# A change to a kernel

A Trainium2 kernel in Tile. Each change is traced through the code before it is run; then its result is given, and at the end why.

## The inputs

From the reference program:

~~~python
kernel_name = 'mk_seq_postln_d1_jaxref_r2_810fc7'
_drawn_inputs = setup_inputs
def setup_inputs(seed: int=0):
    np.random.seed(seed)
    _w = jnp.asarray
    def _L0_attn_setup():
        import jax, jax.numpy as jnp
        import numpy as np
        NUM_HEADS = 16
        key = jax.random.key(seed)
        kx, kq, kk, kv = jax.random.split(key, 4)
        N, S, D = (2, 2048, 512)
        scale = 1.0 / np.sqrt(D)
        x = jax.random.normal(kx, (N, S, D), dtype=jnp.float32)
        Wq = jax.random.normal(kq, (D, D), dtype=jnp.float32) * scale
        Wk = jax.random.normal(kk, (D, D), dtype=jnp.float32) * scale
        Wv = jax.random.normal(kv, (D, D), dtype=jnp.float32) * scale
        return {'x': x, 'Wq': Wq, 'Wk': Wk, 'Wv': Wv}
    _L0_attn_in = _L0_attn_setup()
    def _L0_ffn_setup():
        import jax, jax.numpy as jnp
        import numpy as np
        MAX_VAL = 100.0
        key = jax.random.key(seed)
        k1, k2, k3 = jax.random.split(key, 3)
        B, S, D_IN, D_OUT = (4, 4096, 512, 512)
        x = jax.random.normal(k1, (B, S, D_IN), dtype=jnp.float32)
        weights = jax.random.normal(k2, (D_OUT, D_IN), dtype=jnp.float32)
        scale = jnp.ones((D_OUT,), dtype=jnp.float32)
        bias = jax.random.normal(k3, (D_OUT,), dtype=jnp.float32)
        return {'x': x, 'weights': weights, 'scale': scale, 'bias': bias}
    _L0_ffn_in = _L0_ffn_setup()
    _d = {'L0_attn_x': _L0_attn_in['x'], 'L0_attn_Wq': _L0_attn_in['Wq'], 'L0_attn_Wk': _L0_attn_in['Wk'], 'L0_attn_Wv': _L0_attn_in['Wv'], 'L0_ffn_weights': _L0_ffn_in['weights'], 'L0_ffn_scale': _L0_ffn_in['scale'], 'L0_ffn_bias': _L0_ffn_in['bias']}
    _x0 = _d['L0_attn_x']
    _d['L0_attn_x'] = jax.random.normal(jax.random.fold_in(jax.random.key(seed), 1), (4, 2048, 512), dtype=_x0.dtype)
    del _x0
    return _d
def setup_inputs(seed=0):
    import zlib
    import numpy as np
    out = dict(_drawn_inputs(seed))
    spreads = {'L0_ffn_scale': (1.0, 0.2)}
    factors = {}
    for name, (base, spread) in spreads.items():
        noise = np.random.default_rng([zlib.crc32(name.encode()), seed]).standard_normal(out[name].shape)
        drawn = base * np.exp(spread * noise) if base else spread * noise
        out[name] = jnp.asarray(drawn.astype(out[name].dtype))
    for name, factor in factors.items():
        out[name] = (out[name] * factor).astype(out[name].dtype)
    return out
~~~

## The kernel

This version passes the check below.

~~~python
import math
from collections import defaultdict
from contextlib import ExitStack
import concourse.bass as bass
import concourse.tile as tile
from concourse import mybir
from concourse.bass import ds, ts
from concourse.masks import make_identity
from concourse._compat import with_exitstack
F32 = mybir.dt.float32
BF16 = mybir.dt.bfloat16
AF = mybir.ActivationFunctionType
ALU = mybir.AluOpType
AX = mybir.AxisListType
PSUM = bass.MemoryType.PSUM
@with_exitstack
def kernel_body(
    ctx: ExitStack,
    tc: tile.TileContext,
    x: bass.AP,
    wq: bass.AP,
    wk: bass.AP,
    wv: bass.AP,
    w_ffn: bass.AP,
    ffn_scale: bass.AP,
    ffn_bias: bass.AP,
    out: bass.AP,
):
    nc = tc.nc
    B, S, D = x.shape
    P = 128
    H = 16
    HD = D // H
    HG = 4
    NG = H // HG
    DC = D // P
    QB = 512
    NQB = S // QB
    NTQ = QB // P
    NT = S // P
    NKB = S // QB
    EPS = 1e-5
    MAX_VAL = 100.0
    SM_SCALE = 1.0 / math.sqrt(HD)
    STEPS = NQB * NT
    LEAD = NT + 2
    ctx.enter_context(tc.manual_schedule())
    const = ctx.enter_context(tc.tile_pool(name="const", bufs=1))
    xpool = ctx.enter_context(tc.tile_pool(name="xpool", bufs=NQB))
    stage = ctx.enter_context(tc.tile_pool(name="stage", bufs=4))
    xtpool = ctx.enter_context(tc.tile_pool(name="xtpool", bufs=NQB))
    kpool = ctx.enter_context(tc.tile_pool(name="kpool", bufs=2))
    qpool = ctx.enter_context(tc.tile_pool(name="qpool", bufs=3))
    vpool = ctx.enter_context(tc.tile_pool(name="vpool", bufs=2))
    ppool = ctx.enter_context(tc.tile_pool(name="ppool", bufs=3))
    apool = ctx.enter_context(tc.tile_pool(name="apool", bufs=2))
    work = ctx.enter_context(tc.tile_pool(name="work", bufs=2))
    once = ctx.enter_context(tc.tile_pool(name="once", bufs=1))
    small = ctx.enter_context(tc.tile_pool(name="small", bufs=2))
    psum = ctx.enter_context(tc.tile_pool(name="psum", bufs=1, space=PSUM))
    ps = psum.tile([P, 8, QB], F32, name="ps")
    SINGLE, SUMS = 6, 7
    free = list(range(7))
    def pairs(s):
        return [2 * ((s + i) % 3) for i in range(3)]
    def begin_step(s):
        X, Y, Z = pairs(s)
        free[:] = [Z, Z + 1, SINGLE, X, X + 1, Y, Y + 1]
    def bank(cols=QB):
        i = free.pop(0)
        free.append(i)
        return ps[:, i, :cols]
    def bank3(a, b):
        return bank(a * b).rearrange("p (a b) -> p a b", a=a)
    ident = const.tile([P, P], F32, name="ident")
    make_identity(nc, ident)
    ident_bf = const.tile([P, P], BF16, name="ident_bf")
    nc.vector.tensor_copy(ident_bf, ident)
    ones_bf = const.tile([P, P], BF16, name="ones_bf")
    nc.vector.memset(ones_bf, 1.0)
    ones = const.tile([P, HD], F32, name="ones")
    nc.vector.memset(ones, 1.0)
    power = const.tile([P, NTQ], F32, name="power")
    nc.vector.memset(power, -0.5)
    split = [const.tile([P, NTQ, HG, HD], BF16, name=f"split{i}") for i in range(2)]
    for t in split:
        nc.gpsimd.memset(t, 0.0)
    def load_weight(w, name):
        raw = xpool.tile([P, DC, D], F32, tag="xg", name=f"raw_{name}")
        nc.scalar.dma_start(out=raw, in_=w.rearrange("(c p) i -> p c i", p=P))
        return raw
    def transpose_weight(raw, name):
        wt = const.tile([P, DC, D], F32, name=f"{name}T")
        for ic in range(DC):
            pt = bank3(DC, P)
            for oc in range(DC):
                nc.tensor.transpose(pt[:, oc, :], raw[:, oc, ts(ic, P)], ident)
            nc.scalar.copy(wt[:, ic, :].rearrange("p (c o) -> p c o", c=DC), pt)
        return wt
    raws = {n: load_weight(w, n) for n, w in (("wk", wk), ("wq", wq), ("wv", wv), ("ws", w_ffn))}
    scale_t = const.tile([P, DC], F32, name="scale_t")
    nc.sync.dma_start(out=scale_t, in_=ffn_scale.rearrange("(c p) -> p c", p=P))
    bias_bc = const.tile([P, D], F32, name="bias_bc")
    nc.sync.dma_start(out=bias_bc, in_=ffn_bias.partition_broadcast(P))
    wkT = transpose_weight(raws["wk"], "wk")
    wqT = transpose_weight(raws["wq"], "wq")
    wvT = transpose_weight(raws["wv"], "wv")
    ws = raws["ws"]
    nc.vector.tensor_scalar(ws, ws, 0.0, 2.0, ALU.is_ge, ALU.mult)
    for oc in range(DC):
        nc.vector.tensor_scalar(
            ws[:, oc, :], ws[:, oc, :], 1.0, scale_t[:, oc : oc + 1], ALU.subtract, ALU.mult
        )
    wsT = transpose_weight(ws, "ws")
    xT = {}
    xg = {}
    kT = {}
    qT = {}
    vv = {}
    negm = {}
    parts = {}
    acc = {}
    outs = {}
    def transpose_x(b, g, j):
        if j == 0:
            xT[b, g] = xtpool.tile([P, DC, QB], F32, tag="xT", name=f"xT_{b}_{g}")
        xs = stage.tile([P, D], F32, tag="xs", name="xs")
        nc.sync.dma_start(out=xs, in_=x[b, ds(g * QB + j * P, P), :])
        pt = bank3(DC, P)
        for c in range(DC):
            nc.tensor.transpose(pt[:, c, :], xs[:, ts(c, P)], ident)
        nc.scalar.copy(xT[b, g][:, :, ts(j, P)], pt)
    def load_x(b, g):
        xg[b, g] = xpool.tile([P, NTQ, D], F32, tag="xg", name=f"x_{b}_{g}")
        nc.sync.dma_start(
            out=xg[b, g], in_=x[b, ds(g * QB, QB), :].rearrange("(j p) d -> p j d", p=P)
        )
    def piece(lhs, rhs, dst):
        pp = bank(P)
        for c in range(DC):
            nc.tensor.matmul(
                pp, lhsT=lhs(c), rhs=rhs(c), start=(c == 0), stop=(c == DC - 1)
            )
        nc.scalar.copy(dst, pp)
    def tokens(n, t):
        return lambda c: xT[n // NG, t // NTQ][:, c, ts(t % NTQ, P)]
    def weights(wT, n):
        return lambda c: wT[:, c, ts(n % NG, P)]
    def project_k(n, t):
        if n not in kT:
            kT[n] = kpool.tile([P, S], F32, tag="kT", name="kT")
        piece(weights(wkT, n), tokens(n, t), kT[n][:, ts(t, P)])
    def project_q(n, t):
        qb, j = divmod(t, NTQ)
        if (n, qb) not in qT:
            qT[n, qb] = qpool.tile([P, QB], F32, tag="qT", name="qT")
        piece(weights(wqT, n), tokens(n, t), qT[n, qb][:, ts(j, P)])
    def project_v(n, t):
        if n not in vv:
            vv[n] = vpool.tile([P, NT, P], F32, tag="vv", name="vv")
        piece(tokens(n, t), weights(wvT, n), vv[n][:, t, :])
    def max_unit(s, n, qb, u):
        qc, kb = divmod(u, NKB)
        if u == 0:
            parts[n, qb] = small.tile([P, NTQ, HG, NKB], F32, tag="part", name="part")
        part = parts[n, qb]
        banks = free[:HG]
        for h in range(HG):
            rows = slice(h * HD, (h + 1) * HD)
            nc.tensor.matmul(
                ps[:, banks[h], :], lhsT=qT[n, qb][rows, ts(qc, P)], rhs=kT[n][rows, ts(kb, QB)],
                start=True, stop=True,
            )
        X, Y, Z = pairs(s)
        left = [i for i in (Y, Y + 1, Z, Z + 1, X, X + 1, SINGLE) if i in banks]
        while left:
            i = left.pop(0)
            h, k = banks.index(i), 1
            if left and i % 2 == 0 and left[0] == i + 1 and banks[h + 1 : h + 2] == [i + 1]:
                left.pop(0)
                k = 2
            nc.vector.tensor_reduce(
                part[:, qc, h : h + k, kb], ps[:, i : i + k, :], AX.X, ALU.max, negate=True
            )
    def max_parts(n, qb):
        part = parts.pop((n, qb))
        nm = ps[:, SINGLE, : NTQ * HG].rearrange("p (q h) -> p q h", h=HG)
        sp = split[qb % 2]
        nc.vector.tensor_reduce(nm, part, AX.X, ALU.min)
        for t in range(3):
            nc.vector.tensor_copy(sp[:, :, :, t], nm)
            if t < 2:
                nc.vector.tensor_tensor(nm, nm, sp[:, :, :, t], ALU.subtract)
    def max_rows(n, qb):
        sp = split[qb % 2]
        pt = bank(QB // 2).bitcast(BF16)
        for qc in range(NTQ):
            nc.tensor.transpose(
                pt[:, ts(qc, P)], sp[:, qc, :, :].rearrange("p h d -> p (h d)"), ident_bf
            )
        negm[n, qb] = small.tile([P, QB], BF16, tag="negm", name="negm")
        nc.vector.tensor_copy(negm[n, qb], pt)
    def scores(s, n, qb, kc):
        X, Y, Z = pairs(s)
        banks = [ps[:, i, :] for i in (X, X + 1, Y, Y + 1)]
        for h in range(HG):
            rows = slice(h * HD, (h + 1) * HD)
            nc.tensor.matmul(
                banks[h], lhsT=ones_bf[rows, :], rhs=negm[n, qb][rows, :],
                start=True, stop=False,
            )
        for h in range(HG):
            rows = slice(h * HD, (h + 1) * HD)
            nc.tensor.matmul(
                banks[h], lhsT=kT[n][rows, ts(kc, P)], rhs=qT[n, qb][rows, :],
                start=False, stop=True,
            )
        p = ppool.tile([P, HG, QB], F32, tag="p", name="p")
        for h, i in ((0, X), (2, Y)):
            nc.scalar.activation(p[:, h : h + 2, :], ps[:, i : i + 2, :], AF.Exp, scale=SM_SCALE)
        return p
    def weighted(n, qb, kc, p, before):
        po = ps[:, SUMS, :]
        for h in range(HG):
            cols = slice(h * HD, (h + 1) * HD)
            nc.tensor.matmul(
                po[cols, :], lhsT=vv[n][:, kc, cols], rhs=p[:, h, :],
                start=(kc == 0), stop=(kc == NT - 1),
            )
        if kc == 1:
            acc[n, qb] = apool.tile([P, HG, QB], F32, tag="acc", name="acc")
        if kc > 0:
            a = acc[n, qb]
            nc.gpsimd.tensor_tensor(a, before if kc == 1 else a, p, ALU.add)
        if kc == NT - 1:
            oT = once.tile([P, QB], F32, tag="oT", name="oT")
            nc.scalar.copy(oT, po)
            outs[n, qb] = oT
    def denominators(n, qb):
        a = acc.pop((n, qb))
        pd = bank()
        for h in range(HG):
            nc.tensor.matmul(
                pd[h * HD : (h + 1) * HD, :], lhsT=ones, rhs=a[:, h, :],
                start=True, stop=True,
            )
        nc.vector.reciprocal(pd, pd)
        o = once.tile([P, QB], F32, tag="o", name="o")
        nc.vector.tensor_tensor(o, outs.pop((n, qb)), pd, ALU.mult)
        outs[n, qb] = o
    def add_attention(n, qb):
        b, g = divmod(n, NG)
        o = outs.pop((n, qb))
        pt = bank3(NTQ, P)
        for t in range(NTQ):
            nc.tensor.transpose(pt[:, t, :], o[:, ts(t, P)], ident)
        cols = xg[b, qb][:, :, ts(g, P)]
        nc.vector.tensor_tensor(cols, cols, pt, ALU.add)
    class Finish:
        def __init__(self, b, g):
            self.b, self.g = b, g
            self.mv, self.rs, self.nb, self.nT = {}, {}, {}, {}
        def row(self, j):
            return xg[self.b, self.g][:, j, :]
        def stats(self, i, j):
            if j == 0:
                self.mv[i] = small.tile([P, NTQ, 2], F32, tag=f"mv{i}", name="mv")
            st = small.tile([P, 6], F32, tag="st", name="st")
            nc.vector.bn_stats(st, self.row(j))
            nc.vector.bn_aggr(self.mv[i][:, j, :], st)
        def rstd(self, i):
            ve = small.tile([P, NTQ], F32, tag="ve", name="ve")
            nc.vector.tensor_scalar(ve, self.mv[i][:, :, 1], EPS, None, ALU.add)
            self.rs[i] = small.tile([P, NTQ], F32, tag=f"rs{i}", name="rs")
            nc.gpsimd.tensor_tensor(self.rs[i], ve, power, ALU.pow)
        def shift(self, i):
            self.nb[i] = small.tile([P, NTQ], F32, tag=f"nb{i}", name="nb")
            nc.vector.scalar_tensor_tensor(
                self.nb[i], self.mv[i][:, :, 0], -1.0, self.rs[i], ALU.mult, ALU.mult
            )
        def norm(self, i, j):
            nc.scalar.activation(
                self.row(j), self.row(j), AF.Identity,
                bias=self.nb[i][:, j : j + 1], scale=self.rs[i][:, j : j + 1],
            )
        def turn(self, j):
            pt = bank3(DC, P)
            for c in range(DC):
                nc.tensor.transpose(pt[:, c, :], self.row(j)[:, ts(c, P)], ident)
            self.nT[j] = work.tile([P, DC, P], F32, tag="nT", name="nT")
            nc.scalar.copy(self.nT[j], pt)
        def ffn(self, j, half):
            cols = ts(half, D // 2)
            py = bank(D // 2)
            for c in range(DC):
                nc.tensor.matmul(
                    py, lhsT=self.nT[j][:, c, :], rhs=wsT[:, c, cols],
                    start=(c == 0), stop=(c == DC - 1),
                )
            nc.vector.tensor_tensor(py, py, bias_bc[:, cols], ALU.add)
            nc.vector.tensor_scalar(py, py, MAX_VAL, -MAX_VAL, ALU.min, ALU.max)
            dst = self.row(j)[:, cols]
            nc.vector.tensor_tensor(dst, dst, py, ALU.add)
        def store(self):
            nc.sync.dma_start(
                out=out[self.b, ds(self.g * QB, QB), :].rearrange("(j p) d -> p j d", p=P),
                in_=xg[self.b, self.g],
            )
    N = B * NG
    total = N * STEPS
    beside, behind = defaultdict(list), defaultdict(list)
    load = defaultdict(float)
    def at(step, f, *args, cost=0.0):
        (beside if cost else behind)[step].append(lambda: f(*args))
        load[step] += cost
    def between(first, last, f, *args, cost):
        step = min(range(first, last + 1), key=lambda s: (load[s], s))
        at(step, f, *args, cost=cost)
    for n in range(N):
        b, g = divmod(n, NG)
        s0 = n * STEPS
        for qb in range(NQB):
            first = s0 + NT * qb
            at(first - 3, max_parts, n, qb)
            at(first - 1, max_rows, n, qb, cost=0.3)
            last = first + NT - 1
            at(last + 3, denominators, n, qb, cost=1.0)
            at(last + 4, add_attention, n, qb, cost=0.6)
            if g == NG - 1:
                f = Finish(b, qb)
                for j in range(NTQ):
                    at(last + 5 + j, f.stats, 1, j)
                at(last + 8, f.rstd, 1)
                at(last + 10, f.shift, 1)
                for j in range(NTQ):
                    at(last + 10 + 3 * j, f.norm, 1, j)
                    at(last + 12 + 3 * j, f.turn, j, cost=0.5)
                    at(last + 13 + 3 * j, f.ffn, j, 0, cost=1.7)
                    at(last + 14 + 3 * j, f.ffn, j, 1, cost=1.7)
                    at(last + 14 + 3 * j, f.stats, 2, j)
                at(last + 24, f.rstd, 2)
                at(last + 26, f.shift, 2)
                for j in range(NTQ):
                    at(last + 26 + j, f.norm, 2, j)
                at(last + 29, f.store)
    for n in range(N):
        b, g = divmod(n, NG)
        s0 = n * STEPS
        ready = [s0 - STEPS + 1] * NQB
        if g == 0:
            for i in range(NQB):
                at(s0 + 16 * i - 2, load_x, b, i)
                start = s0 - STEPS + (2, 10, 20, 31)[i]
                for j in range(NTQ):
                    at(start + j, transpose_x, b, i, j, cost=0.5)
                ready[i] = start + NTQ + 1
        for t in range(NT):
            between(ready[t // NTQ], s0 - LEAD - 1, project_k, n, t, cost=1.0)
        for t in range(NT):
            qb, j = divmod(t, NTQ)
            last = s0 + NT * qb - LEAD + NTQ * j - 1
            if g == NG - 1:
                last = min(last, s0 + (0, 9, 19, 30)[qb])
            between(max(s0 + NT * (qb - 2), s0 - 40), last, project_q, n, t, cost=1.0)
        for t in range(NT):
            between(max(s0 - 40, ready[t // NTQ]), s0 - 1, project_v, n, t, cost=1.0)
    held = before = None
    lo, hi = min(beside), max(max(beside), max(behind))
    for s in range(lo, hi + 1):
        now = None
        begin_step(s)
        if 0 <= s < total:
            n, at_n = divmod(s, STEPS)
            qb, kc = divmod(at_n, NT)
            now = (n, qb, kc, scores(s, n, qb, kc))
        for f in beside[s]:
            f()
        if 0 <= s + LEAD < total:
            n, at_n = divmod(s + LEAD, STEPS)
            max_unit(s, n, *divmod(at_n, NT))
        if held is not None:
            weighted(*held, before)
            before = held[3]
        held = now
        for f in behind[s]:
            f()
_INS = [
    "L0_attn_x",
    "L0_attn_Wq",
    "L0_attn_Wk",
    "L0_attn_Wv",
    "L0_ffn_weights",
    "L0_ffn_scale",
    "L0_ffn_bias",
]
_OUTS = [((4, 2048, 512), "float32")]
def kernel(**inputs):
    import numpy as _np
    import concourse.bacc as _bacc
    import concourse.tile as _tile
    from concourse import mybir as _mybir
    from concourse.bass_utils import run_bass_kernel_spmd as _run
    nc = _bacc.Bacc("TRN2", target_bir_lowering=False, num_devices=1)
    arrays, args = {}, []
    for name in _INS:
        a = _np.ascontiguousarray(inputs[name])
        arrays[f"in_{name}_dram"] = a
        args.append(nc.dram_tensor(f"in_{name}_dram", a.shape, _mybir.dt.from_np(a.dtype), kind="ExternalInput").ap())
    for i, (shape, dtype) in enumerate(_OUTS):
        dt = _mybir.dt.from_np(_np.dtype(dtype))
        args.append(nc.dram_tensor(f"out_{i}_dram", shape, dt, kind="ExternalOutput").ap())
    with _tile.TileContext(nc) as tc:
        kernel_body(tc, *args)
    r = _run(nc, [arrays], core_ids=[0])
    got = tuple(r.results[0][f"out_{i}_dram"] for i in range(len(_OUTS)))
    return got[0]
~~~

## The check

Each version is built for the chip and then run in the instruction-level simulator with its race detector on. The run must end, and the outputs must be finite and agree with the reference within bounds. A version can fail by a data race, a semaphore race, a deadlock, NaN or inf, wrong values, a read of memory that it has not written, or a refusal by the build. The simulator fills memory that was never written with NaN and refuses most reads of bytes that still belong to an earlier tile. Tile gives a tile its slot at its first write; tiles of one tag take their slots in the order in which the code first writes them, while other ready work may be reordered; a deadlock over slots is found when the kernel is built.

## Change 1, to the kernel above

~~~diff
--- before.py
+++ after.py
@@ -43,11 +43,14 @@
     MAX_VAL = 100.0
     SM_SCALE = 1.0 / math.sqrt(HD)
     STEPS = NQB * NT
+    THIRDS = (0, 172, 344, D)
     LEAD = NT + 2
     ctx.enter_context(tc.manual_schedule())
     const = ctx.enter_context(tc.tile_pool(name="const", bufs=1))
-    xpool = ctx.enter_context(tc.tile_pool(name="xpool", bufs=NQB))
+    xpool = ctx.enter_context(tc.tile_pool(name="xpool", bufs=2))
     stage = ctx.enter_context(tc.tile_pool(name="stage", bufs=4))
+    cpool = ctx.enter_context(tc.tile_pool(name="cpool", bufs=2))
+    dram = ctx.enter_context(tc.tile_pool(name="dram", bufs=1, space=bass.MemoryType.DRAM))
     xtpool = ctx.enter_context(tc.tile_pool(name="xtpool", bufs=NQB))
     kpool = ctx.enter_context(tc.tile_pool(name="kpool", bufs=2))
     qpool = ctx.enter_context(tc.tile_pool(name="qpool", bufs=3))
@@ -60,18 +63,24 @@
     psum = ctx.enter_context(tc.tile_pool(name="psum", bufs=1, space=PSUM))
     ps = psum.tile([P, 8, QB], F32, name="ps")
     SINGLE, SUMS = 6, 7
-    free = list(range(7))
+    used = []
+    order = list(range(7))
     def pairs(s):
         return [2 * ((s + i) % 3) for i in range(3)]
     def begin_step(s):
         X, Y, Z = pairs(s)
-        free[:] = [Z, Z + 1, SINGLE, X, X + 1, Y, Y + 1]
+        used.clear()
+        order[:] = [Z, Z + 1, SINGLE] + ([] if 0 <= s < total else [X, X + 1, Y, Y + 1])
     def bank(cols=QB):
-        i = free.pop(0)
-        free.append(i)
+        i = order[len(used) % len(order)]
+        used.append(i)
         return ps[:, i, :cols]
     def bank3(a, b):
         return bank(a * b).rearrange("p (a b) -> p a b", a=a)
+    def max_banks(s):
+        X, Y, Z = pairs(s)
+        fresh = [i for i in (Z, Z + 1, SINGLE) if i not in used]
+        return (fresh + [X, X + 1] + [i for i in (Z, Z + 1, SINGLE) if i in used])[:HG]
     ident = const.tile([P, P], F32, name="ident")
     make_identity(nc, ident)
     ident_bf = const.tile([P, P], BF16, name="ident_bf")
@@ -86,7 +95,10 @@
     for t in split:
         nc.gpsimd.memset(t, 0.0)
     def load_weight(w, name):
-        raw = xpool.tile([P, DC, D], F32, tag="xg", name=f"raw_{name}")
+        if name == "ws":
+            raw = xpool.tile([P, DC, D], F32, tag="xg", name="raw_ws")
+        else:
+            raw = ppool.tile([P, DC, D], F32, tag="p", name=f"raw_{name}")
         nc.scalar.dma_start(out=raw, in_=w.rearrange("(c p) i -> p c i", p=P))
         return raw
     def transpose_weight(raw, name):
@@ -113,7 +125,10 @@
         )
     wsT = transpose_weight(ws, "ws")
     xT = {}
+    xin = {}
+    res = {}
     xg = {}
+    xc = {}
     kT = {}
     qT = {}
     vv = {}
@@ -121,20 +136,22 @@
     parts = {}
     acc = {}
     outs = {}
+    rec = {}
+    coming = [(b, g, j) for b in range(B) for g in range(NQB) for j in range(NTQ)]
+    def load_x():
+        if coming:
+            b, g, j = coming.pop(0)
+            xin[b, g, j] = stage.tile([P, D], F32, tag="xs", name="xs")
+            nc.sync.dma_start(out=xin[b, g, j], in_=x[b, ds(g * QB + j * P, P), :])
     def transpose_x(b, g, j):
         if j == 0:
             xT[b, g] = xtpool.tile([P, DC, QB], F32, tag="xT", name=f"xT_{b}_{g}")
-        xs = stage.tile([P, D], F32, tag="xs", name="xs")
-        nc.sync.dma_start(out=xs, in_=x[b, ds(g * QB + j * P, P), :])
+        xs = xin.pop((b, g, j))
         pt = bank3(DC, P)
         for c in range(DC):
             nc.tensor.transpose(pt[:, c, :], xs[:, ts(c, P)], ident)
-        nc.scalar.copy(xT[b, g][:, :, ts(j, P)], pt)
-    def load_x(b, g):
-        xg[b, g] = xpool.tile([P, NTQ, D], F32, tag="xg", name=f"x_{b}_{g}")
-        nc.sync.dma_start(
-            out=xg[b, g], in_=x[b, ds(g * QB, QB), :].rearrange("(j p) d -> p j d", p=P)
-        )
+        nc.vector.tensor_copy(xT[b, g][:, :, ts(j, P)], pt)
+        load_x()
     def piece(lhs, rhs, dst):
         pp = bank(P)
         for c in range(DC):
@@ -164,7 +181,9 @@
         if u == 0:
             parts[n, qb] = small.tile([P, NTQ, HG, NKB], F32, tag="part", name="part")
         part = parts[n, qb]
-        banks = free[:HG]
+        banks = max_banks(s)
+        if n == qb == 0:
+            kb, qc = divmod(u, NTQ)
         for h in range(HG):
             rows = slice(h * HD, (h + 1) * HD)
             nc.tensor.matmul(
@@ -219,14 +238,14 @@
         for h, i in ((0, X), (2, Y)):
             nc.scalar.activation(p[:, h : h + 2, :], ps[:, i : i + 2, :], AF.Exp, scale=SM_SCALE)
         return p
-    def weighted(n, qb, kc, p, before):
-        po = ps[:, SUMS, :]
+    def weighted(n, qb, kc, p, some):
         for h in range(HG):
             cols = slice(h * HD, (h + 1) * HD)
             nc.tensor.matmul(
-                po[cols, :], lhsT=vv[n][:, kc, cols], rhs=p[:, h, :],
+                ps[cols, SUMS, some], lhsT=vv[n][:, kc, cols], rhs=p[:, h, some],
                 start=(kc == 0), stop=(kc == NT - 1),
             )
+    def add_up(n, qb, kc, p, before):
         if kc == 1:
             acc[n, qb] = apool.tile([P, HG, QB], F32, tag="acc", name="acc")
         if kc > 0:
@@ -234,7 +253,7 @@
             nc.gpsimd.tensor_tensor(a, before if kc == 1 else a, p, ALU.add)
         if kc == NT - 1:
             oT = once.tile([P, QB], F32, tag="oT", name="oT")
-            nc.scalar.copy(oT, po)
+            nc.scalar.copy(oT, ps[:, SUMS, :])
             outs[n, qb] = oT
     def denominators(n, qb):
         a = acc.pop((n, qb))
@@ -244,22 +263,47 @@
                 pd[h * HD : (h + 1) * HD, :], lhsT=ones, rhs=a[:, h, :],
                 start=True, stop=True,
             )
-        nc.vector.reciprocal(pd, pd)
-        o = once.tile([P, QB], F32, tag="o", name="o")
-        nc.vector.tensor_tensor(o, outs.pop((n, qb)), pd, ALU.mult)
-        outs[n, qb] = o
+        dT = once.tile([P, QB], F32, tag="dT", name="dT")
+        nc.vector.tensor_copy(dT, pd)
+        acc[n, qb] = dT
+    def turn_back(src):
+        pt = bank3(NTQ, P)
+        for t in range(NTQ):
+            nc.tensor.transpose(pt[:, t, :], src[:, ts(t, P)], ident)
+        return pt.rearrange("p t (h r) -> p t h r", h=HG)
+    def reciprocals(n, qb):
+        pd = turn_back(acc.pop((n, qb)))
+        rec[n, qb] = small.tile([P, NTQ, HG, 1], F32, tag="rec", name="rec")
+        nc.vector.reciprocal(rec[n, qb], pd[:, :, :, 0:1])
+    def load_columns(n, qb):
+        b, g = divmod(n, NG)
+        xc[n, qb] = cpool.tile([P, NTQ, P], F32, tag="xc", name="xc")
+        nc.sync.dma_start(
+            out=xc[n, qb],
+            in_=x[b, ds(qb * QB, QB), ts(g, P)].rearrange("(j p) d -> p j d", p=P),
+        )
     def add_attention(n, qb):
         b, g = divmod(n, NG)
-        o = outs.pop((n, qb))
-        pt = bank3(NTQ, P)
-        for t in range(NTQ):
-            nc.tensor.transpose(pt[:, t, :], o[:, ts(t, P)], ident)
-        cols = xg[b, qb][:, :, ts(g, P)]
-        nc.vector.tensor_tensor(cols, cols, pt, ALU.add)
+        pt = turn_back(outs.pop((n, qb)))
+        by = rec.pop((n, qb)).to_broadcast([P, NTQ, HG, HD])
+        nc.vector.tensor_tensor(pt, pt, by, ALU.mult)
+        cols = xc.pop((n, qb))
+        nc.vector.tensor_tensor(cols, cols, pt.rearrange("p t h r -> p t (h r)"), ALU.add)
+        if g == 0:
+            res[b, qb] = dram.tile([QB, D], F32, tag=f"res{qb}", name=f"res_{b}_{qb}", bufs=2)
+        nc.sync.dma_start(
+            out=res[b, qb][:, ts(g, P)].rearrange("(j p) d -> p j d", p=P), in_=cols
+        )
     class Finish:
         def __init__(self, b, g):
             self.b, self.g = b, g
             self.mv, self.rs, self.nb, self.nT = {}, {}, {}, {}
+        def load(self):
+            xg[self.b, self.g] = xpool.tile([P, NTQ, D], F32, tag="xg", name="xg")
+            nc.sync.dma_start(
+                out=xg[self.b, self.g],
+                in_=res.pop((self.b, self.g)).rearrange("(j p) d -> p j d", p=P),
+            )
         def row(self, j):
             return xg[self.b, self.g][:, j, :]
         def stats(self, i, j):
@@ -288,10 +332,10 @@
             for c in range(DC):
                 nc.tensor.transpose(pt[:, c, :], self.row(j)[:, ts(c, P)], ident)
             self.nT[j] = work.tile([P, DC, P], F32, tag="nT", name="nT")
-            nc.scalar.copy(self.nT[j], pt)
-        def ffn(self, j, half):
-            cols = ts(half, D // 2)
-            py = bank(D // 2)
+            nc.vector.tensor_copy(self.nT[j], pt)
+        def ffn(self, j, third):
+            cols = slice(THIRDS[third], THIRDS[third + 1])
+            py = bank(cols.stop - cols.start)
             for c in range(DC):
                 nc.tensor.matmul(
                     py, lhsT=self.nT[j][:, c, :], rhs=wsT[:, c, cols],
@@ -304,86 +348,123 @@
         def store(self):
             nc.sync.dma_start(
                 out=out[self.b, ds(self.g * QB, QB), :].rearrange("(j p) d -> p j d", p=P),
-                in_=xg[self.b, self.g],
+                in_=xg.pop((self.b, self.g)),
             )
     N = B * NG
     total = N * STEPS
-    beside, behind = defaultdict(list), defaultdict(list)
-    load = defaultdict(float)
-    def at(step, f, *args, cost=0.0):
-        (beside if cost else behind)[step].append(lambda: f(*args))
-        load[step] += cost
-    def between(first, last, f, *args, cost):
-        step = min(range(first, last + 1), key=lambda s: (load[s], s))
-        at(step, f, *args, cost=cost)
-    for n in range(N):
-        b, g = divmod(n, NG)
-        s0 = n * STEPS
-        for qb in range(NQB):
-            first = s0 + NT * qb
-            at(first - 3, max_parts, n, qb)
-            at(first - 1, max_rows, n, qb, cost=0.3)
-            last = first + NT - 1
-            at(last + 3, denominators, n, qb, cost=1.0)
-            at(last + 4, add_attention, n, qb, cost=0.6)
-            if g == NG - 1:
-                f = Finish(b, qb)
-                for j in range(NTQ):
-                    at(last + 5 + j, f.stats, 1, j)
-                at(last + 8, f.rstd, 1)
-                at(last + 10, f.shift, 1)
-                for j in range(NTQ):
-                    at(last + 10 + 3 * j, f.norm, 1, j)
-                    at(last + 12 + 3 * j, f.turn, j, cost=0.5)
-                    at(last + 13 + 3 * j, f.ffn, j, 0, cost=1.7)
-                    at(last + 14 + 3 * j, f.ffn, j, 1, cost=1.7)
-                    at(last + 14 + 3 * j, f.stats, 2, j)
-                at(last + 24, f.rstd, 2)
-                at(last + 26, f.shift, 2)
-                for j in range(NTQ):
-                    at(last + 26 + j, f.norm, 2, j)
-                at(last + 29, f.store)
+    behind = defaultdict(list)
+    tasks = {"small": [], "big": []}
+    done = {}
+    def at(step, f, *args):
+        behind[step].append(lambda: f(*args))
+    def task(kind, first, last, f, *args, after=None, gap=1):
+        tasks[kind].append((last, first, len(tasks[kind]), f, args, after, gap))
+        return kind, len(tasks[kind]) - 1
+    def finish(b, qb, a, every):
+        f = Finish(b, qb)
+        at(a, f.load)
+        for j in range(NTQ):
+            at(a + 3 + j // 2, f.stats, 1, j)
+        at(a + 4, f.rstd, 1)
+        at(a + 6, f.shift, 1)
+        for j in range(NTQ):
+            t = a + 7 + every * j
+            at(t, f.norm, 1, j)
+            turned = task("small", t + 1, t + 3, f.turn, j)
+            for k in range(3):
+                task("big", t + 2, t + max(every, 6), f.ffn, j, k, after=turned)
+            at(t + max(every, 6), f.stats, 2, j)
+        e = a + 7 + every * (NTQ - 1) + max(every, 6)
+        at(e, f.rstd, 2)
+        at(e + 2, f.shift, 2)
+        for j in range(NTQ):
+            at(e + 2 + j // 2, f.norm, 2, j)
+        at(e + 3, f.store)
+    turned = {}
+    start = -LEAD - 9
     for n in range(N):
         b, g = divmod(n, NG)
         s0 = n * STEPS
         ready = [s0 - STEPS + 1] * NQB
-        if g == 0:
-            for i in range(NQB):
-                at(s0 + 16 * i - 2, load_x, b, i)
-                start = s0 - STEPS + (2, 10, 20, 31)[i]
-                for j in range(NTQ):
-                    at(start + j, transpose_x, b, i, j, cost=0.5)
-                ready[i] = start + NTQ + 1
+        for i in range(NQB):
+            if g:
+                break
+            first = start if n == 0 else s0 - STEPS + (2, 10, 20, 31)[i]
+            last = -LEAD + NTQ * i - 2 if n == 0 else first + 2 * NTQ
+            for j in range(NTQ):
+                turned[b, i, j] = task("small", first, last, transpose_x, b, i, j)
+            ready[i] = first
         for t in range(NT):
-            between(ready[t // NTQ], s0 - LEAD - 1, project_k, n, t, cost=1.0)
-        for t in range(NT):
-            qb, j = divmod(t, NTQ)
-            last = s0 + NT * qb - LEAD + NTQ * j - 1
+            i, j = divmod(t, NTQ)
+            free = s0 - STEPS + 1 if n else start
+            task("big", max(free, ready[i]), s0 - LEAD - 1 + i * (1 if n else NTQ),
+                 project_k, n, t, after=turned[b, i, j])
+            last = s0 + NT * i - LEAD + NTQ * j - 1
+            if n == 0 and i == 0:
+                last = -LEAD - 1
             if g == NG - 1:
-                last = min(last, s0 + (0, 9, 19, 30)[qb])
-            between(max(s0 + NT * (qb - 2), s0 - 40), last, project_q, n, t, cost=1.0)
-        for t in range(NT):
-            between(max(s0 - 40, ready[t // NTQ]), s0 - 1, project_v, n, t, cost=1.0)
+                last = min(last, s0 + (0, 9, 19, 30)[i])
+            task("big", max(s0 + NT * (i - 2), start), last, project_q, n, t,
+                 after=turned[b, i, j])
+            task("big", max(s0 - STEPS + 2, ready[i], start), s0 + t if n == 0 else s0 - 1,
+                 project_v, n, t, after=turned[b, i, j])
+        for qb in range(NQB):
+            first = s0 + NT * qb
+            last = first + NT - 1
+            at(first - 3, max_parts, n, qb)
+            task("small", first - 1, first - 1, max_rows, n, qb)
+            at(last + 2, load_columns, n, qb)
+            d = task("big", last + 4, last + 7, denominators, n, qb)
+            r = task("small", last + 5, last + 9, reciprocals, n, qb, after=d)
+            task("small", last + 6, last + 11, add_attention, n, qb, after=r)
+            if g == NG - 1:
+                if b < B - 1:
+                    finish(b, qb, (b + 1) * NG * STEPS + qb * STEPS + 4, 13)
+                else:
+                    finish(b, qb, last + 13, 3)
+    def choose(s):
+        chosen = []
+        for kind in ("small", "big"):
+            some = sorted(t for t in tasks[kind] if t[1] <= s and t[2] not in gone[kind])
+            some = [t for t in some if t[5] is None or done.get(t[5], s) + t[6] <= s]
+            must = [t for t in some if t[0] <= s]
+            for t in must or some[:1]:
+                gone[kind].add(t[2])
+                done[kind, t[2]] = s
+                chosen.append(t)
+        return chosen
+    for _ in range(4):
+        load_x()
+    gone = {"small": set(), "big": set()}
     held = before = None
-    lo, hi = min(beside), max(max(beside), max(behind))
-    for s in range(lo, hi + 1):
+    s = start - 1
+    while s < total or len(gone["big"]) < len(tasks["big"]) or s <= max(behind):
         now = None
         begin_step(s)
         if 0 <= s < total:
             n, at_n = divmod(s, STEPS)
             qb, kc = divmod(at_n, NT)
             now = (n, qb, kc, scores(s, n, qb, kc))
-        for f in beside[s]:
-            f()
-        if 0 <= s + LEAD < total:
-            n, at_n = divmod(s + LEAD, STEPS)
-            max_unit(s, n, *divmod(at_n, NT))
+        fillers = choose(s)
+        for t in fillers:
+            t[3](*t[4])
+        if fillers or (held is not None and held[2] in (0, NT - 1)):
+            cut = (slice(0, 0), slice(0, QB))
+        else:
+            cut = (slice(0, QB - P), slice(QB - P, QB))
+        for i in range(2):
+            if held is not None and cut[i].stop > cut[i].start:
+                weighted(*held, cut[i])
+            if i == 0 and 0 <= s + LEAD < total:
+                n, at_n = divmod(s + LEAD, STEPS)
+                max_unit(s, n, *divmod(at_n, NT))
         if held is not None:
-            weighted(*held, before)
+            add_up(*held, before)
             before = held[3]
         held = now
         for f in behind[s]:
             f()
+        s += 1
 _INS = [
     "L0_attn_x",
     "L0_attn_Wq",
~~~

### Trace

1. The diff, in order.
- `THIRDS` is added: 0, 172, 344, 512. `xpool` goes from 4 bufs to 2. `cpool` (2 bufs) and a DRAM pool are new.
- `free` is replaced by `used`/`order`, and `max_banks` picks the PSUM banks for `max_unit`.
- `raw_wk`, `raw_wq` and `raw_wv` move to `ppool` tag "p"; `raw_ws` stays in tag "xg".
- `load_x` prefetches `xs` through `xin` and `coming`. Two copies move to VectorE.
- `max_unit` reorders (kb, qc) for n = qb = 0.
- `weighted` takes a column slice of bank 7; `add_up` is split off.
- `denominators` writes `dT`, `reciprocals` writes `rec`, and `load_columns` writes `xc`.
- `add_attention` stores into DRAM `res`; `Finish.load` reads it back into tag "xg".
- `ffn` runs in thirds. The schedule becomes deadline lists with `choose`.

2. Weights. `raw_wk`, `raw_wq` and `raw_wv` are [128, 4, 512] F32, 8 KiB a partition, the same as `p` tiles, in 3 slots. The first `p` is written at step 0, after every `transpose_weight`. All three are released by then.

3. Prefetch. Does `xin.pop((b, g, j))` always find its key? Four loads precede the loop, and each `transpose_x` adds one. Tasks sort by `last`, then `first`, then list index. For n=0 the deadlines are -20, -16, -12, -8 for i = 0..3, and for later batches they rise with i, so transposes follow the order of `coming`. Transpose k finds load k, and load k+4 takes the slot whose last reader was just issued. Closed.

4. Deadlines of projections. With LEAD 18, `start` is -27. For n=0, `transpose_x` runs one per step from -27 to -12. K tokens of i=0 are due at -19, i=1 at -15, i=2 at -11, i=3 at -7. `max_unit` at step -18+u uses kb = u//4, so kb=1 is first read at -14, after -15. For n>0, block i is due at s0-19+i and read first at s0-18+i. V column t for n=0 is due at step t and read by `weighted` at t+1. The writes come first in every case.

5. Slots of K, Q, V, xT. `kT[n]` starts at s0-63; `kT[n-2]` is last read by scores at s0-65. `vv[n]` starts at s0-62; `vv[n-2]` is last read by `weighted` at s0-64. `qT` i starts at s0+16(i-2), when only i-2 and i-1 are live. For batch 1, xT tiles start no earlier than 194, 202, 212, 223; the n=3 Q readers are due by 192, 201, 211, 222. No slot is requested early here.

6. PSUM. Could `max_banks` choose a bank still being read? In a scoring step it may take X and X+1, just after scores and the Exp that reads them. That is a write after a read on tracked banks, so a semaphore orders it. The cut in `weighted` gives columns 0:384 and 384:512, but only for kc 1..14; kc=0, which alone has `start=True`, covers all 512 in one call. The Trainium skill's page on PSUM says a `first_mm` clears bits over the bank and the written quadrants. Each head writes its own 32-partition quadrant, so no head clears another's, and no later slice clears anything.

7. New tail of attention. `dT` is written at last+4..7 and read by last+9; `oT` is written at last+1 and read by last+11; the next `oT` comes at last+17. `acc` of a block lives from first+2 to at most last+7, and the third tile of the rotation begins at last+19. `xc` has two slots and is read within 10 steps or so of its load. The `reciprocal` and `mult` read one PSUM tensor each, and `rec` is in SBUF, so the operands are legal. `res` has its four column groups written by n = 4b..4b+3 before `load` for b < 3 at 256(b+1)+64qb+4. For b=3, `load` is at last+13, after the latest `add_attention` at last+11.

8. Tag "xg", now two slots. Users are `raw_ws` (released before the loop) and each `Finish.load`. For b < 3: a = 256(b+1)+64qb+4, `every` = 13, e = a+7+39+13 = a+59, store at e+3 = a+62. Consecutive loads are 64 apart, so one tile is live at a time. For b = 3: a = last+13, `every` = 3, e = a+7+9+6 = a+22, store at a+25, loads 16 apart: two live among themselves.

9. Do the two regimes meet? Take b=2, qb=3: a = 768+192+4 = 964, store at 1026. Take n=15, s0=960. For qb=0, last = 975, load at 988, store at 1013. For qb=1, last = 991, load at 1004, store at 1029. So at step 1004:
- xg[2,3] is live from 964 to 1026,
- xg[3,0] is live from 988 to 1013,
- xg[3,1] asks for a slot.
Three tiles want two slots.

10. Is anything about xg[2,3] finished early enough? `norm(1, j)` runs at t = 971+13j: 971, 984, 997, 1010. Its `turn`, `ffn`, second stats (1023), second norms (1025, 1026) and `store` are all issued after 1004. For xg[3,0], j=3 has norm at 1004, `stats(2, 3)` at 1010, and `store` at 1013. Neither tile can be released before the load at 1004.

11. Could the load simply wait? It is `nc.sync.dma_start` on the SP queue. With `tc.manual_schedule()` the code's order is kept, and the stores of xg[2,3] at 1026 and xg[3,0] at 1013 are also `nc.sync.dma_start`, behind it on that same queue. A wait for a slot is held by the issuing sequencer before dispatch; the skill's DMA page says DMA engines do not wait on semaphores themselves. The load needs a release that follows the store, and the store sits behind the load. That closes a cycle, whichever of the two slots is chosen.

12. Does any delay in `choose` rescue it? No: `load`, `norm`, `stats` and `store` are placed with `at`, at fixed steps. The small tag `rs1` shows the same overlap: b2q3's is read to 1010, b3q0's to 1004, b3q1's is written at 1008, which is tight under rotation too.

13. Space: tag "xg" gives back 16 KiB, while `xc` adds 4 KiB, and `dT` replaces `o` at the same size. No shortage appears.

14. Weighing. Races, stale reads and values closed in steps 3 to 7. The slot cycle in "xg" is certain on every schedule that keeps the written order, and it is met when the build assigns slots, before any simulation. The forecast is a deadlock found at the build, at the load of xg[3,1].

Verdict before the run: it deadlocks (chance of passing: 5 in 100).

### Result

The version deadlocked.

~~~text
DeadlockException: Deadlock detected!
Tile xg_32198 (needed by I-32199, InstDMACopy from kernel.py::303) is waiting for a slot of tag 'xg' (without tag= or offset=, a tile's tag is its name) of pool 'xpool' (bufs=2); all of that tag's slots are held by xg_30933, xg_31666.
If the tiles on a line above must be live at the same time, raise bufs= for their tag or give some of them another tag.
  line 493, in kernel: with _tile.TileContext(nc) as tc:
~~~

## Trying a fix

Steps 9 to 11 found this fault: `xg_32198` at kernel.py::303 is `xg[3,1]` in `Finish.load`, while `xg_30933` and `xg_31666` are `xg[2,3]` and `xg[3,0]`, holding both `xpool` slots. The slow block `xg[2,3]` must store before step 1004.

~~~diff
--- before.py
+++ after.py
@@ -420,5 +420,6 @@
             if g == NG - 1:
                 if b < B - 1:
-                    finish(b, qb, (b + 1) * NG * STEPS + qb * STEPS + 4, 13)
+                    every = 7 if (b, qb) == (B - 2, NQB - 1) else 13
+                    finish(b, qb, (b + 1) * NG * STEPS + qb * STEPS + 4, every)
                 else:
                     finish(b, qb, last + 13, 3)
~~~

With `every` 7, `xg[2,3]` loads at 964 and stores at 964 + 10 + 28 = 1002, before 1004, so two slots suffice. Its `rs1` ends at 992 and its last `nT` is due by 999, easing those two-slot tags too. No space is added. Its `ffn` thirds meet the remaining projections of n=15 in a tighter window, but deadlines still precede `stats`. A hidden fault after step 1004 remains the main risk. Chance of passing: 84 in 100.

The patched version passed the check.

The run confirms that storing `xg[2,3]` at 1002 removes the deadlock with `bufs=2` kept. The message names the tiles by number only; the printed steps make them these three blocks, and the patch, which changes only block b=2, qb=3, bears that out. The patched version was not run on a chip. "must store before step 1004" holds only if the loads stay put; a third slot or a later load was not tried. The patch cures the fault, giving up the 13-step spacing of one block.

## Why change 1 failed

The deciding rule is in the check's text and in the build's message: a tile needs a slot at its first write, and that write waits while every slot of its tag is held by a live tile. Where `tc.manual_schedule()` keeps the code's order, a wait whose release is written later on the same queue cannot end. Before change 1, four `xpool` slots and one finishing pace for every batch protected the loads of the x blocks in tag "xg", which `load_x` then issued. The change halved the slots and spread the rows of a block 13 steps apart in every batch but the last, which keeps 3, so the last batch's blocks caught up with the slow one before them.

On a chip. The build stops while the instructions are being ordered, so no program exists and nothing reaches a chip.

The trace in hindsight. The forecast was right. Step 9 decided it, with steps 8 and 11; its numbers recount correctly, and the message confirms two holders and one waiter.

Step 10 is false in "are all issued after 1004": for b=2 qb=3 the turns of j = 0, 1, 2 are due by 974, 987 and 1000, and `stats(2, 0)` and `stats(2, 1)` fall at 984 and 997. The store at 1026 still holds the slot.

Step 12 is false in "shows the same overlap": b3q0's `rs1` is last read at 1004, before b3q1's write at 1008, so only one older tile is live.

Step 11 rests on a guess that `tc.manual_schedule()` keeps the written order; the deadlock supports it. The pass shows that no fault is left in the patched version for the check. Because the patch also ends the slow block's `rs1` and `nT` tiles earlier, it does not show that change 1 had no second fault in those tags.

To carry over. When a change lowers a tag's `bufs` or moves the first or last use of its tiles, list the load and last-use step of each tile, above all where one step formula hands over to another, and count how many are live at each new load. More than `bufs` is a deadlock where the release can only come behind the waiting load.
